# A change to a kernel

A Trainium2 kernel in raw Bass for eight cores. Each change is traced through the code before it is run; then its result is given, and at the end why.

## The inputs

From the reference program:

~~~python
kernel_name = 'mk_dlrm_tower_d1_rec_r8_507c0c'
~~~

The reference program's inputs, by name, type and shape, before any split over the cores:

~~~text
r_dense_x: float32 [2048, 128]
ids: int32 [2048, 26]
tbl_0: float32 [1000, 128]
tbl_1: float32 [1250, 128]
tbl_2: float32 [125000, 128]
tbl_3: float32 [1250, 128]
tbl_4: float32 [1000, 128]
tbl_5: float32 [1250, 128]
tbl_6: float32 [12500, 128]
tbl_7: float32 [1250, 128]
tbl_8: float32 [12500, 128]
tbl_9: float32 [12500, 128]
tbl_10: float32 [12500, 128]
tbl_11: float32 [12500, 128]
tbl_12: float32 [1000, 128]
tbl_13: float32 [1250, 128]
tbl_14: float32 [12500, 128]
tbl_15: float32 [1250, 128]
tbl_16: float32 [1250, 128]
tbl_17: float32 [1000, 128]
tbl_18: float32 [1000, 128]
tbl_19: float32 [12500, 128]
tbl_20: float32 [12500, 128]
tbl_21: float32 [1000, 128]
tbl_22: float32 [1250, 128]
tbl_23: float32 [1250, 128]
tbl_24: float32 [1250, 128]
tbl_25: float32 [1000, 128]
W_top1: float32 [479, 512]
b_top1: float32 [512]
W_top2: float32 [512, 256]
b_top2: float32 [256]
W_top3: float32 [256, 1]
~~~

## The kernel

This version passes the check below.

~~~python
from contextlib import ExitStack
import concourse.bass as bass
from concourse import mybir
F32 = mybir.dt.float32
F32R = mybir.dt.float32r
F16 = mybir.dt.float16
I32 = mybir.dt.int32
ALU = mybir.AluOpType
ACT = mybir.ActivationFunctionType
P = 128
NCORES = 8
NTILE = 2
BLK = NTILE * P
H1, H2 = 512, 256
NH1, NH2 = H1 // P, H2 // P
ROWS = (1000, 1250, 125000, 1250, 1000, 1250, 12500, 1250, 12500, 12500, 12500, 12500, 1000,
        1250, 12500, 1250, 1250, 1000, 1000, 12500, 12500, 1000, 1250, 1250, 1250, 1000)
NF = len(ROWS)
NHOT = 10
HOT = sorted(range(NF), key=lambda f: (ROWS[f], f))[:NHOT]
COLD = [f for f in range(NF) if f not in HOT]
NCOLD = len(COLD)
ORDER = [NF] + COLD + HOT
PITCH = 32
NCH = [-(-ROWS[f] // P) for f in HOT]
CH0 = [sum(NCH[:t]) for t in range(NHOT + 1)]
LOADS = [[0], [1], [2, 3, 4], [5, 6, 7], [8, 9]]
LOAD_OF = {t: n for n, ts in enumerate(LOADS) for t in ts}
PAIR = 2
NPAIR_HOT = NHOT // PAIR
assert NHOT % PAIR == 0
NSPLIT = 3
SPLIT_CH = max(NCH)
NPLACE = 2
PER_BANK = 4
NGROUP = NCOLD // PER_BANK
assert NCOLD % PER_BANK == 0
QUAD = 32
NQ = P // QUAD
SLOT = 64
PER_ZBANK = 512 // SLOT
NZBANK = QUAD // PER_ZBANK
NPART = 2
PART = QUAD // NPART
DOTS = NF
assert 2 * DOTS <= SLOT
NDIRECT = 4
FIRST_DIRECT = NF + 1 - NQ * NDIRECT
NREST = FIRST_DIRECT - 1
assert NREST * NREST <= P
REST, DENSE = NDIRECT, NDIRECT + 1
NSTEP = NDIRECT + 2
NPAIR = NF * (NF + 1) // 2
def direct_feature(j, k):
    return FIRST_DIRECT + NDIRECT * j + k
EARLY = [("O", 0), ("O", 1), ("T", 0, 0), ("O", 2), ("T", 0, 1), ("O", 3), ("T", 0, 2), ("O", 4), ("O", 5),
         ("T", 0, 3), ("O", 6), ("T", 1, 0), ("O", 7), ("T", 1, 1), ("O", 8), ("O", 9)]
LATE = [("T", 1, 2), ("T", 1, 3)]
FILLS = EARLY + LATE
NEARLY = len(EARLY)
FILL_OF = [FILLS.index(("O", t)) for t in range(NHOT)]
ONES_ROW, SIGN_ROW = NHOT, 32
SPREAD_ROWS = SIGN_ROW + NHOT
assert ONES_ROW < SIGN_ROW
def members(g):
    return range(PER_BANK * g, PER_BANK * (g + 1))
def pair_tables(j):
    return range(PAIR * j, PAIR * (j + 1))
def hot_runs(j):
    runs, at = [], 0
    for c in range(max(NCH[t] for t in pair_tables(j))):
        ts = [t for t in pair_tables(j) if c < NCH[t]]
        runs.append((c, ts, at))
        at += len(ts)
    return runs
def cols(s):
    return slice(P * s, P * (s + 1))
def laid_out(**widths):
    at, parts = 0, {}
    for name, width in widths.items():
        parts[name] = slice(at, at + width)
        at += width
    return parts, at
EARLY_PARTS, EARLY_WIDTH = laid_out(ident=P, dense_t=BLK)
WEIGHT_PARTS, WEIGHT_WIDTH = laid_out(w1=NSTEP * H1 - H1, w2=NH1 * H2, w3=NH2, b1=NH1, b2=NH2, w1_dense=H1)
SPREAD_PARTS, SPREAD_WIDTH = laid_out(ids=BLK + 2, weights=NHOT * P // 2)
def last_fill(s):
    return max(n for n, f in enumerate(FILLS) if f[0] == "O" or f[1] == s) + 1
def build(nc, d, cold_tables, out):
    with ExitStack() as ctx:
        def sb(name, shape, dt=F32):
            return ctx.enter_context(nc.sbuf_tensor(name, shape, dt))
        def psum(name):
            return ctx.enter_context(nc.psum_tensor(name, [P, 512], F32))
        def sem(name):
            return ctx.enter_context(nc.semaphore(name))
        ids_lim = sb("ids_lim", [P, NTILE + 2, NCOLD], I32)
        ids_neg = sb("ids_neg", [P, NTILE, NCOLD], I32)
        ids_ok = sb("ids_ok", [P, NTILE, NCOLD], I32)
        hot_load = sb("hot_load_sb", [SPREAD_ROWS, SPREAD_WIDTH], I32)
        hot_lim = hot_load[0:NHOT, SPREAD_PARTS["ids"]]
        spread = hot_load[:, SPREAD_PARTS["weights"]].bitcast(F16).rearrange("r (t p) -> r t p", p=P)
        hot_ids = sb("hot_ids", [SPREAD_ROWS, BLK], F16)
        behind = sb("behind", [P, NHOT, BLK], F16)
        emb = [sb(f"emb{s}", [P, NCOLD, P]) for s in range(NTILE)]
        embT = sb("embT", [P, BLK, PITCH])
        raw = sb("raw", [P, CH0[NHOT], P])
        tab_hi = [sb(f"tab_hi{k}", [P, SPLIT_CH, P], F32R) for k in range(NSPLIT)]
        tab_lo = [sb(f"tab_lo{k}", [P, SPLIT_CH, P], F32R) for k in range(NSPLIT)]
        hot = [sb(f"hot{k}", [P, BLK * max(sum(NCH[t] for t in pair_tables(j)) for j in range(k, NPAIR_HOT, NPLACE))],
                  F32R) for k in range(NPLACE)]
        rest = [emb[s][0:NREST, 0:NREST, :] for s in range(NTILE)]
        early_sb = sb("early_sb", [P, EARLY_WIDTH])
        ident_sb, dense_t = (early_sb[:, EARLY_PARTS[name]] for name in ("ident", "dense_t"))
        z = sb("z", [P, DENSE, BLK])
        weights_sb = sb("weights_sb", [P, WEIGHT_WIDTH])
        w1_sb, w2_sb, w3_sb, b1_sb, b2_sb, w1_dense = (weights_sb[:, WEIGHT_PARTS[name]] for name in
                                                       ("w1", "w2", "w3", "b1", "b2", "w1_dense"))
        w1_sb = w1_sb.rearrange("p (k h) -> p k h", h=H1)
        w2_sb = w2_sb.rearrange("p (m h) -> p m h", h=H2)
        h1 = sb("h1", [P, NH1, BLK])
        h2 = sb("h2", [P, NH2, BLK])
        y = sb("y", [1, BLK])
        tp = [psum(f"tp{k}") for k in range(2)]
        hp = [psum(f"hp{k}") for k in range(2)]
        dots = ctx.enter_context(nc.psum_tensor("dots", [P, QUAD, SLOT], F32))
        zp = [dots[:, PER_ZBANK * k:PER_ZBANK * (k + 1), :].rearrange("p i g -> p (i g)") for k in range(NZBANK)]
        spread_bank = zp + [hp[1]]
        assert NPAIR_HOT <= len(spread_bank)
        def fill_bank(n):
            return (tp + hp)[n % 4] if n < NEARLY else tp[n % 2]
        def layer_bank(s, m):
            return ((hp + tp)[m] if s == 0 else zp[m])[:, 0:P]
        def second_bank(s, n):
            return (hp, tp)[s][n][:, 0:P]
        def out_bank(s):
            return (hp, tp)[s][0][0:1, 0:P]
        def dot_slots(i0, n):
            return dots[:, i0:i0 + n, 0:2 * DOTS].rearrange("p i (e g) -> p i e g", g=DOTS)
        ids_in = sem("ids_in")
        hot_in = sem("hot_in")
        early_in = sem("early_in")
        weights_in = sem("weights_in")
        tables_in = [sem(f"tables_in{n}") for n in range(len(LOADS))]
        dense_put = sem("dense_put")
        pad_zero = sem("pad_zero")
        hot_cleared = sem("hot_cleared")
        clamped = sem("clamped")
        hot_clamped = sem("hot_clamped")
        ids_spread = sem("ids_spread")
        behind_ready = sem("behind_ready")
        table_hi = sem("table_hi")
        table_lo = sem("table_lo")
        hot_made = sem("hot_made")
        gathered = [[sem(f"gathered{s}_{g}") for g in range(NGROUP)] for s in range(NTILE)]
        filled = sem("filled")
        emptied = sem("emptied")
        interacted = [sem(f"interacted{s}") for s in range(NTILE)]
        dots_by_vector = [sem(f"dots_by_vector{s}") for s in range(NTILE)]
        dots_by_scalar = [sem(f"dots_by_scalar{s}") for s in range(NTILE)]
        rest_by_vector = [sem(f"rest_by_vector{s}") for s in range(NTILE)]
        rest_by_scalar = [sem(f"rest_by_scalar{s}") for s in range(NTILE)]
        rest_in = [sem(f"rest_in{s}") for s in range(NTILE)]
        h1_full = [sem(f"h1_full{s}") for s in range(NTILE)]
        h1_ready = [sem(f"h1_ready{s}") for s in range(NTILE)]
        h2_full = [sem(f"h2_full{s}") for s in range(NTILE)]
        h2_ready = [sem(f"h2_ready{s}") for s in range(NTILE)]
        y_full = [sem(f"y_full{s}") for s in range(NTILE)]
        y_ready = sem("y_ready")
        stored = sem("stored")
        def hot_chunk(t, c):
            j = t // PAIR
            at = next(at + ts.index(t) for chunk, ts, at in hot_runs(j) if chunk == c)
            return hot[j % NPLACE][:, BLK * at:BLK * (at + 1)]
        def raw_of(t):
            return raw[:, CH0[t]:CH0[t + 1], :]
        block = ctx.enter_context(nc.Block())
        @block.sync
        def _(sp):
            def load_tables(n):
                chunks = slice(CH0[LOADS[n][0]], CH0[LOADS[n][-1] + 1])
                sp.dma_start(raw[:, chunks, :], d["hot_tables"][:, chunks, :]).then_inc(tables_in[n], 16)
            sp.dma_start(ids_lim[:], d["ids_cold"]).then_inc(ids_in, 16)
            load_tables(0)
            load_tables(1)
            sp.dma_start(early_sb[:], d["early"]).then_inc(early_in, 16)
            for n in range(2, len(LOADS)):
                load_tables(n)
            sp.dma_start(weights_sb[:], d["weights"]).then_inc(weights_in, 16)
            for s in range(NTILE):
                sp.wait_ge(rest_by_vector[s], NPART)
                sp.wait_ge(rest_by_scalar[s], NPART)
                sp.dma_start(z[0:NREST * NREST, REST, cols(s)], rest[s]).then_inc(rest_in[s], 16)
            sp.wait_ge(y_ready, NTILE)
            sp.dma_start(out, y[:]).then_inc(stored, 16)
            sp.wait_ge(stored, 16)
        @block.gpsimd
        def _(pool):
            nc.gpsimd.memset(embT[:, :, NF + 1:PITCH], 0.0).then_inc(pad_zero, 1)
            pool.wait_ge(clamped, 3)
            for s in range(NTILE):
                for n in range(NCOLD):
                    nc.gpsimd.indirect_dma_start(
                        emb[s][:, n, :], None, cold_tables[n],
                        bass.IndirectOffsetOnAxis(ids_ok[:, s, n:n + 1], 0),
                    ).then_inc(gathered[s][n // PER_BANK], 16)
        def place(copy, s, part, quadrants, rest_done, direct_done):
            for c in quadrants:
                row = QUAD * c + PART * part
                last = copy(rest[s][:, :, row:row + PART],
                            dot_slots(PART * part, PART)[QUAD * c:QUAD * c + NREST, :, c % 2, 0:NREST
                                                         ].rearrange("a i b -> a b i"))
            last.then_inc(rest_done, 1)
            for c in quadrants:
                row = P * s + QUAD * c + PART * part
                for j in range(NQ):
                    b = direct_feature(j, 0) - 1
                    last = copy(z[QUAD * j:QUAD * (j + 1), 0:NDIRECT, row:row + PART],
                                dot_slots(PART * part, PART)[QUAD * c:QUAD * (c + 1), :, c % 2, b:b + NDIRECT
                                                             ].rearrange("a i b -> a b i"))
            last.then_inc(direct_done, 1)
        @block.scalar
        def _(act):
            act.dma_start(hot_load[:], d["hot_load"]).then_inc(hot_in, 16)
            def keep_behind(j):
                act.wait_ge(ids_spread, j + 1)
                nc.scalar.copy(behind[:, PAIR * j:PAIR * (j + 1), :],
                               spread_bank[j][:].rearrange("p (t b) -> p t b", b=BLK)).then_inc(behind_ready, 1)
            def make_high(t):
                act.wait_ge(tables_in[LOAD_OF[t]], 16)
                if t >= NSPLIT:
                    act.wait_ge(filled, FILL_OF[t - NSPLIT] + 1)
                nc.scalar.copy(tab_hi[t % NSPLIT][:, 0:NCH[t], :], raw_of(t)).then_inc(table_hi, 1)
            def empty(n):
                act.wait_ge(filled, n + 1)
                bank = fill_bank(n)
                if FILLS[n][0] == "O":
                    nc.scalar.copy(embT[:, :, 1 + NCOLD + FILLS[n][1]], bank[:, 0:BLK]).then_inc(emptied, 1)
                else:
                    _, s, g = FILLS[n]
                    m = members(g)
                    nc.scalar.copy(embT[:, cols(s), 1 + m[0]:2 + m[-1]].rearrange("d b f -> d f b"),
                                   bank[:, 0:P * len(m)].rearrange("d (f b) -> d f b", b=P)).then_inc(emptied, 1)
            def place_dots(s, part):
                act.wait_ge(interacted[s], part + 1)
                place(nc.scalar.copy, s, part, (2, 3), rest_by_scalar[s], dots_by_scalar[s])
            def relu_first(s, m):
                act.wait_ge(h1_full[s], m + 1)
                nc.scalar.activation(h1[:, m, cols(s)], layer_bank(s, m), ACT.Relu, bias=b1_sb[:, m:m + 1]
                                     ).then_inc(h1_ready[s], 1)
            def relu_second(s):
                for n in range(NH2):
                    act.wait_ge(h2_full[s], n + 1)
                    nc.scalar.activation(h2[:, n, cols(s)], second_bank(s, n), ACT.Relu, bias=b2_sb[:, n:n + 1]
                                         ).then_inc(h2_ready[s], 1)
            def output(s):
                act.wait_ge(y_full[s], 1)
                nc.scalar.copy(y[:, cols(s)], out_bank(s)).then_inc(y_ready, 1)
            for j in range(NPAIR_HOT):
                keep_behind(j)
            rounded = 0
            for n in range(NEARLY):
                while rounded < min(NHOT, NSPLIT) and FILL_OF[rounded] - 1 <= n:
                    make_high(rounded)
                    rounded += 1
                empty(n)
                if rounded >= NSPLIT and rounded < NHOT and n >= FILL_OF[rounded - NSPLIT]:
                    make_high(rounded)
                    rounded += 1
            for part in range(NPART):
                place_dots(0, part)
            for n in range(NEARLY, len(FILLS)):
                empty(n)
            for part in range(NPART):
                place_dots(1, part)
            act.wait_ge(weights_in, 16)
            for m in range(NH1):
                relu_first(0, m)
            for m in range(NH1):
                relu_first(1, m)
                if m == 1:
                    relu_second(0)
            output(0)
            relu_second(1)
            output(1)
        @block.vector
        def _(dve):
            nc.vector.memset(hot_ids[:], 1.0).then_inc(hot_cleared, 1)
            dve.wait_ge(ids_in, 16)
            ids_raw = ids_lim[:, 0:NTILE, :]
            rows, top = (ids_lim[:, NTILE + k:NTILE + k + 1, :].broadcast_to([P, NTILE, NCOLD]) for k in range(2))
            nc.vector.scalar_tensor_tensor(out=ids_neg[:], in0=ids_raw, scalar=0, in1=rows,
                                           op0=ALU.is_lt, op1=ALU.mult).then_inc(clamped, 1)
            dve.wait_ge(clamped, 1)
            nc.vector.tensor_tensor(ids_neg[:], ids_raw, ids_neg[:], ALU.add).then_inc(clamped, 1)
            dve.wait_ge(clamped, 2)
            nc.vector.scalar_tensor_tensor(out=ids_ok[:], in0=ids_neg[:], scalar=0, in1=top,
                                           op0=ALU.max, op1=ALU.min).then_inc(clamped, 1)
            dve.wait_ge(hot_in, 16)
            dve.wait_ge(hot_cleared, 1)
            hot_raw, hot_least, hot_top = hot_lim[:, 0:BLK], hot_lim[:, BLK:BLK + 1], hot_lim[:, BLK + 1:BLK + 2]
            nc.vector.tensor_scalar(hot_ids[0:NHOT, :], hot_raw, hot_least, hot_top, ALU.max, ALU.min)
            nc.vector.tensor_scalar(hot_ids[SIGN_ROW:SPREAD_ROWS, :], hot_raw, 0, None, ALU.is_lt
                                    ).then_inc(hot_clamped, 1)
            def make_hot(j):
                dve.wait_ge(behind_ready, j + 1)
                if j >= NPLACE:
                    dve.wait_ge(filled, FILL_OF[PAIR * (j - NPLACE) + PAIR - 1] + 1)
                for c, ts, at in hot_runs(j):
                    last = nc.vector.tensor_scalar(
                        hot[j % NPLACE][:, BLK * at:BLK * (at + len(ts))].rearrange("p (t b) -> p t b", b=BLK),
                        behind[:, ts[0]:ts[-1] + 1, :], float(c), None, ALU.is_equal)
                last.then_inc(hot_made, 1)
            def make_low(t):
                dve.wait_ge(table_hi, t + 1)
                if t >= NSPLIT:
                    dve.wait_ge(filled, FILL_OF[t - NSPLIT] + 1)
                half = NCH[t] // 2
                for c in (slice(0, half), slice(half, NCH[t])):
                    last = nc.vector.tensor_tensor(tab_lo[t % NSPLIT][:, c, :], raw_of(t)[:, c, :],
                                                   tab_hi[t % NSPLIT][:, c, :].bitcast(F32), ALU.subtract)
                last.then_inc(table_lo, 1)
            for j in range(NPAIR_HOT):
                make_hot(j)
                if j == 1:
                    dve.wait_ge(early_in, 16)
                    for s in range(NTILE):
                        nc.vector.tensor_copy(embT[:, cols(s), 0].rearrange("d (h i e) -> d h e i", h=2, e=2),
                                              dense_t[:, cols(s)].rearrange("d (h e i) -> d h e i", h=2, e=2)
                                              ).then_inc(dense_put, 1)
                for t in pair_tables(j):
                    make_low(t)
            for s in range(NTILE):
                for part in range(NPART):
                    dve.wait_ge(interacted[s], part + 1)
                    place(nc.vector.tensor_copy, s, part, (0, 1), rest_by_vector[s], dots_by_vector[s])
        @block.tensor
        def _(pe):
            pe.wait_ge(hot_in, 16)
            pe.wait_ge(hot_clamped, 1)
            for t in range(NHOT):
                j, k = divmod(t, PAIR)
                last = nc.tensor.matmul(spread_bank[j][:, BLK * k:BLK * (k + 1)], spread[:, t, :], hot_ids[:],
                                        start=True, stop=True)
                if k == PAIR - 1:
                    last.then_inc(ids_spread, 1)
            def fill(n):
                bank = fill_bank(n)
                if FILLS[n][0] == "O":
                    t = FILLS[n][1]
                    pe.wait_ge(hot_made, t // PAIR + 1)
                    pe.wait_ge(table_lo, t + 1)
                else:
                    _, s, g = FILLS[n]
                    pe.wait_ge(gathered[s][g], 16 * PER_BANK)
                before = [e for e in range(n) if fill_bank(e) is bank]
                if before:
                    pe.wait_ge(emptied, before[-1] + 1)
                if FILLS[n][0] == "O":
                    for c in range(NCH[t]):
                        nc.tensor.matmul(bank[:, 0:BLK], tab_hi[t % NSPLIT][:, c, :], hot_chunk(t, c),
                                         start=(c == 0), stop=False)
                        last = nc.tensor.matmul(bank[:, 0:BLK], tab_lo[t % NSPLIT][:, c, :], hot_chunk(t, c),
                                                start=False, stop=(c == NCH[t] - 1))
                else:
                    for k, m in enumerate(members(g)):
                        last = nc.tensor.transpose(bank[:, P * k:P * (k + 1)], emb[s][:, m, :], ident_sb)
                last.then_inc(filled, 1)
            def interact(s, part):
                if part == 0:
                    pe.wait_ge(emptied, last_fill(s))
                    pe.wait_ge(dense_put, s + 1)
                if s > 0:
                    pe.wait_ge(dots_by_vector[s - 1], part + 1)
                    pe.wait_ge(dots_by_scalar[s - 1], part + 1)
                for i in range(PART * part, PART * (part + 1)):
                    for h in range(2):
                        b = P * s + 2 * QUAD * h + 2 * i
                        last = nc.tensor.matmul(
                            dot_slots(i, 1)[2 * QUAD * h:2 * QUAD * (h + 1), 0, :, :],
                            embT[:, b:b + 2, :].rearrange("d e f -> d (e f)"), embT[:, b:b + 2, 1:NF + 1],
                            start=True, stop=True)
                last.then_inc(interacted[s], 1)
            def first_layer(s, m):
                columns = slice(P * m, P * (m + 1))
                nc.tensor.matmul(layer_bank(s, m), w1_dense[:, columns], dense_t[:, cols(s)], start=True, stop=False)
                for k in range(NDIRECT):
                    nc.tensor.matmul(layer_bank(s, m), w1_sb[:, k, columns], z[:, k, cols(s)],
                                     start=False, stop=False)
                pe.wait_ge(rest_in[s], 16)
                nc.tensor.matmul(layer_bank(s, m), w1_sb[0:NREST * NREST, REST, columns],
                                 z[0:NREST * NREST, REST, cols(s)], start=False, stop=True).then_inc(h1_full[s], 1)
            def second_layer(s):
                for n in range(NH2):
                    for m in range(NH1):
                        pe.wait_ge(h1_ready[s], m + 1)
                        last = nc.tensor.matmul(second_bank(s, n), w2_sb[:, m, P * n:P * (n + 1)], h1[:, m, cols(s)],
                                                start=(m == 0), stop=(m == NH1 - 1))
                    last.then_inc(h2_full[s], 1)
            def output(s):
                pe.wait_ge(h2_ready[s], NH2)
                for n in range(NH2):
                    last = nc.tensor.matmul(out_bank(s), w3_sb[:, n:n + 1], h2[:, n, cols(s)],
                                            start=(n == 0), stop=(n == NH2 - 1))
                last.then_inc(y_full[s], 1)
            pe.wait_ge(early_in, 16)
            for n in range(NEARLY):
                if n == 3:
                    pe.wait_ge(behind_ready, NPAIR_HOT)
                fill(n)
            pe.wait_ge(pad_zero, 1)
            for part in range(NPART):
                interact(0, part)
            for n in range(NEARLY, len(FILLS)):
                fill(n)
            for part in range(NPART):
                interact(1, part)
            pe.wait_ge(weights_in, 16)
            for m in range(NH1):
                first_layer(0, m)
            pe.wait_ge(dots_by_vector[1], NPART)
            pe.wait_ge(dots_by_scalar[1], NPART)
            first_layer(1, 0)
            first_layer(1, 1)
            second_layer(0)
            first_layer(1, 2)
            output(0)
            first_layer(1, 3)
            second_layer(1)
            output(1)
def pair_row(f, g):
    return f * (2 * NF + 1 - f) // 2 + g - f - 1
def kernel(**inputs):
    import numpy as np
    import concourse.bacc as bacc
    from concourse.bass_utils import run_bass_kernel_spmd
    ids = np.asarray(inputs["ids"])
    dense = np.asarray(inputs["r_dense_x"])
    batch = ids.shape[0]
    assert batch == NCORES * BLK
    w1 = np.asarray(inputs["W_top1"])
    w1_laid = np.zeros((DENSE, P, H1), w1.dtype)
    for j in range(NQ):
        for k in range(NDIRECT):
            b = direct_feature(j, k)
            for a in range(b):
                w1_laid[k, QUAD * j + a] = w1[pair_row(*sorted((ORDER[a], ORDER[b])))]
    for b in range(1, NREST + 1):
        for a in range(b):
            w1_laid[REST, NREST * a + b - 1] = w1[pair_row(*sorted((ORDER[a], ORDER[b])))]
    spread = np.zeros((SPREAD_ROWS, NHOT, P), np.float16)
    for t in range(NHOT):
        spread[t, t] = 1
        spread[ONES_ROW, t] = -NCH[t] * np.arange(P)
        spread[SIGN_ROW + t, t] = ROWS[HOT[t]]
    limit = np.broadcast_to(np.array([[ROWS[f] for f in COLD], [ROWS[f] - 1 for f in COLD]], np.int32), (P, 2, NCOLD))
    hot_limit = np.array([[-ROWS[f], ROWS[f] - 1] for f in HOT], np.int32)
    def whole(parts, width, **arrays):
        laid = np.zeros((P, width), np.float32)
        for name, part in parts.items():
            if name in arrays:
                laid[:, part] = arrays[name]
        return laid
    hot_tables = np.zeros((P, CH0[NHOT], P), np.float32)
    for t, f in enumerate(HOT):
        padded = np.zeros((P * NCH[t], P), np.float32)
        padded[:ROWS[f]] = inputs[f"tbl_{f}"]
        hot_tables[:, CH0[t]:CH0[t + 1]] = padded.reshape(P, NCH[t], P)
    same = {
        "hot_tables": hot_tables,
        "weights": whole(
            WEIGHT_PARTS, WEIGHT_WIDTH,
            w1=w1_laid.transpose(1, 0, 2).reshape(P, -1), w1_dense=w1[NPAIR:],
            w2=np.asarray(inputs["W_top2"]).reshape(NH1, P, H2).transpose(1, 0, 2).reshape(P, -1),
            w3=np.asarray(inputs["W_top3"]).reshape(NH2, P).T,
            b1=np.asarray(inputs["b_top1"]).reshape(NH1, P).T, b2=np.asarray(inputs["b_top2"]).reshape(NH2, P).T),
    }
    for f in COLD:
        same[f"tbl_{f}"] = np.ascontiguousarray(inputs[f"tbl_{f}"])
    in_maps = []
    for core in range(NCORES):
        mine = slice(BLK * core, BLK * (core + 1))
        cold = ids[mine][:, COLD].reshape(NTILE, P, NCOLD).transpose(1, 0, 2)
        hot_load = np.zeros((SPREAD_ROWS, SPREAD_WIDTH), np.int32)
        hot_load[0:NHOT, SPREAD_PARTS["ids"]] = np.concatenate([ids[mine][:, HOT].T, hot_limit], axis=1)
        hot_load[:, SPREAD_PARTS["weights"]] = spread.reshape(SPREAD_ROWS, -1).view(np.int32)
        dense_t = dense[mine].reshape(NTILE, 2, QUAD, 2, P).transpose(4, 0, 1, 3, 2).reshape(P, BLK)
        in_maps.append({
            "ids_cold": np.ascontiguousarray(np.concatenate([cold, limit], axis=1)),
            "hot_load": hot_load,
            "early": whole(EARLY_PARTS, EARLY_WIDTH, ident=np.eye(P), dense_t=dense_t),
            **same,
        })
    nc = bacc.Bacc("TRN2", target_bir_lowering=False, num_devices=NCORES)
    d = {name: nc.dram_tensor(name, a.shape, mybir.dt.from_np(a.dtype), kind="ExternalInput").ap()
         for name, a in in_maps[0].items()}
    out = nc.dram_tensor("out", (1, BLK), F32, kind="ExternalOutput").ap()
    build(nc, d, [d[f"tbl_{f}"] for f in COLD], out)
    r = run_bass_kernel_spmd(nc, in_maps, core_ids=list(range(NCORES)))
    outs = [r.results[core]["out"].reshape(NTILE, 2, 2, QUAD).transpose(0, 1, 3, 2) for core in range(NCORES)]
    return np.concatenate([o.reshape(BLK, 1) for o in outs], axis=0)
~~~

## The check

Each version is built for the chip and then run in the instruction-level simulator with its race detector on. The run must end, and the outputs must be finite and agree with the reference within bounds. A version can fail by a data race, a semaphore race, a deadlock, NaN or inf, wrong values, a read of memory that it has not written, or a refusal by the build. The simulator fills memory that was never written with NaN and refuses most reads of bytes that still belong to an earlier tile.

## Change 1, to the kernel above

~~~diff
--- before.py
+++ after.py
@@ -53,6 +53,7 @@
 NPAIR = NF * (NF + 1) // 2
 def direct_feature(j, k):
     return FIRST_DIRECT + NDIRECT * j + k
+IN_FLIGHT = 4
 EARLY = [("O", 0), ("O", 1), ("T", 0, 0), ("O", 2), ("T", 0, 1), ("O", 3), ("T", 0, 2), ("O", 4), ("O", 5),
          ("T", 0, 3), ("O", 6), ("T", 1, 0), ("O", 7), ("T", 1, 1), ("O", 8), ("O", 9)]
 LATE = [("T", 1, 2), ("T", 1, 3)]
@@ -130,7 +131,7 @@
         def fill_bank(n):
             return (tp + hp)[n % 4] if n < NEARLY else tp[n % 2]
         def layer_bank(s, m):
-            return ((hp + tp)[m] if s == 0 else zp[m])[:, 0:P]
+            return (hp[m % 2] if s == 0 else zp[m])[:, 0:P]
         def second_bank(s, n):
             return (hp, tp)[s][n][:, 0:P]
         def out_bank(s):
@@ -200,6 +201,10 @@
             pool.wait_ge(clamped, 3)
             for s in range(NTILE):
                 for n in range(NCOLD):
+                    i = s * NCOLD + n - IN_FLIGHT
+                    if i >= 0:
+                        ss, nn = divmod(i, NCOLD)
+                        pool.wait_ge(gathered[ss][nn // PER_BANK], 16 * (nn % PER_BANK + 1))
                     nc.gpsimd.indirect_dma_start(
                         emb[s][:, n, :], None, cold_tables[n],
                         bass.IndirectOffsetOnAxis(ids_ok[:, s, n:n + 1], 0),
@@ -269,18 +274,20 @@
                     rounded += 1
             for part in range(NPART):
                 place_dots(0, part)
-            for n in range(NEARLY, len(FILLS)):
-                empty(n)
+            empty(NEARLY)
+            act.wait_ge(weights_in, 16)
+            relu_first(0, 0)
+            relu_first(0, 1)
+            empty(NEARLY + 1)
+            relu_first(0, 2)
+            relu_first(0, 3)
             for part in range(NPART):
                 place_dots(1, part)
-            act.wait_ge(weights_in, 16)
-            for m in range(NH1):
-                relu_first(0, m)
-            for m in range(NH1):
+            relu_second(0)
+            relu_first(1, 0)
+            output(0)
+            for m in range(1, NH1):
                 relu_first(1, m)
-                if m == 1:
-                    relu_second(0)
-            output(0)
             relu_second(1)
             output(1)
         @block.vector
@@ -383,6 +390,8 @@
                 last.then_inc(interacted[s], 1)
             def first_layer(s, m):
                 columns = slice(P * m, P * (m + 1))
+                if s == 0 and m >= 2:
+                    pe.wait_ge(h1_ready[0], m - 1)
                 nc.tensor.matmul(layer_bank(s, m), w1_dense[:, columns], dense_t[:, cols(s)], start=True, stop=False)
                 for k in range(NDIRECT):
                     nc.tensor.matmul(layer_bank(s, m), w1_sb[:, k, columns], z[:, k, cols(s)],
@@ -411,21 +420,24 @@
             pe.wait_ge(pad_zero, 1)
             for part in range(NPART):
                 interact(0, part)
-            for n in range(NEARLY, len(FILLS)):
-                fill(n)
+            fill(NEARLY)
+            pe.wait_ge(weights_in, 16)
+            pe.wait_ge(dots_by_vector[0], NPART)
+            pe.wait_ge(dots_by_scalar[0], NPART)
+            first_layer(0, 0)
+            first_layer(0, 1)
+            fill(NEARLY + 1)
+            first_layer(0, 2)
+            first_layer(0, 3)
             for part in range(NPART):
                 interact(1, part)
-            pe.wait_ge(weights_in, 16)
-            for m in range(NH1):
-                first_layer(0, m)
+            second_layer(0)
             pe.wait_ge(dots_by_vector[1], NPART)
             pe.wait_ge(dots_by_scalar[1], NPART)
             first_layer(1, 0)
-            first_layer(1, 1)
-            second_layer(0)
-            first_layer(1, 2)
             output(0)
-            first_layer(1, 3)
+            for m in range(1, NH1):
+                first_layer(1, m)
             second_layer(1)
             output(1)
 def pair_row(f, g):
~~~

### Trace

1. The hunks, in order.
- `IN_FLIGHT = 4` is a new constant.
- `layer_bank(0, m)` becomes `hp[m % 2]`. Tile 0's four first-layer groups now use banks hp0, hp1, hp0, hp1 instead of hp0, hp1, tp0, tp1.
- The gpsimd loop gets waits on `gathered[ss][nn // PER_BANK]` for values 16, 32, 48, 64.
- The scalar stream interleaves `empty(16)`, `empty(17)` and the four `relu_first(0, m)`. It moves `relu_second(0)` after `place_dots(1, ..)` and `output(0)` after `relu_first(1, 0)`.
- `first_layer` waits on `h1_ready[0]` for m = 2, 3.
- The tensor stream has the matching order, plus waits on `dots_by_vector[0]` and `dots_by_scalar[0]`.

2. Gather loop by hand. NCOLD = 16, so i = 16s + n - 4.
- s=0, n=0..3: i is negative and there is no wait. Four indirect DMAs are issued, each with `.then_inc(gathered[s][n // PER_BANK], 16)`, all on `gathered[0][0]`.
- n=4: i=0, a wait for `gathered[0][0]` >= 16.
- n=5, 6, 7: waits for >= 32, 48, 64.
- s=1, n=2: i=14, `gathered[0][3]` >= 48.
- s=1, n=15: i=27, ss=1, nn=11, `gathered[1][2]` >= 64.
Every index is in range. The last four gathers (28..31) are awaited only by the tensor engine, at 64.

3. Can the wait at n=4 be met by different increments? Gathers 0, 1, 2 and 3 are all in flight and all add to `gathered[0][0]`. Each DMA's 16 is made of one +1 from each of up to 16 SDMA engines. The Trainium skill's DMA page says that completion is not FIFO. It also says that with two DMAs in flight on one semaphore, an intermediate threshold can pass on the later DMA's increments. The value 16 can be gather 0 complete, or eight engines of gather 0 and eight of gather 1. The same holds at 32 and 48. Only 64 is unambiguous, because nothing else adds to that semaphore.

4. Does some other line order gathers 0..3 among themselves? The only earlier wait in the loop is `pool.wait_ge(clamped, 3)`, and gathers 0..3 go out back to back. Sharing the gpsimd queue does not order their increments on the one semaphore. So the intermediate waits are ambiguous. They guard no data: each gather writes its own `emb[s][:, n, :]`, and the tensor engine still waits for `16 * PER_BANK`. Values cannot change from this. What remains is a semaphore race in form, at the first wait of the loop.

5. Can the throttle deadlock? Each awaited gather was issued four trips earlier, and gathers wait for no consumer. It cannot.

6. Bank hp0 before `first_layer(0, 0)`. The last fills on hp0 and hp1 are n=14 and n=15. `interact(0, 0)` waits for `emptied` >= `last_fill(0)` = 16, so both were drained. Fill 16 goes to tp0 after `emptied` >= 13, and fill 17 to tp1 after >= 14. These closed.

7. Tile 0's z. `first_layer(0, 0)` now follows waits for `dots_by_vector[0]` and `dots_by_scalar[0]` >= 2, which cover the direct rows. `pe.wait_ge(rest_in[s], 16)` covers REST. `weights_in` is awaited first on both engines.

8. Reuse of hp within the first layer. m=2 waits `h1_ready[0]` >= 1, so `relu_first(0, 0)` has read hp0. m=3 waits >= 2, so hp1 is free. Both hold.

9. Reuse of hp by `second_layer(0)`, where `second_bank(0, n)` is hp[n]. For n=0, m=0 it waits `h1_ready[0]` >= 1, then writes hp0 with `start=True`. hp0 now holds the group of m=2, read by `relu_first(0, 2)`, whose increment makes `h1_ready[0]` 3. Does an intervening wait cover it? Between them the tensor engine runs `interact(1, 0)` and `interact(1, 1)`, which wait `emptied` >= 18, `dense_put` >= 2 and the tile-0 dots semaphores. On ScalarE, `empty(17)` is before `relu_first(0, 2)`, so `emptied` = 18 says nothing about that read. The dots of tile 0 are earlier still.

10. So the m=0 and m=1 matmuls of `second_layer(0)` write hp0 with no order against ScalarE's read of hp0. Only m=2 waits for >= 3. In time, 64 interaction matmuls probably let the read finish, but no semaphore says so. This is a PSUM data race. The n=1 group on hp1 follows the wait for 4 and is safe.

11. Cross-engine order. ScalarE's `relu_first(0, 0..1)` is met by the tensor engine before fill 17. `rest_in[0]` comes from SP after the tile-0 places, which precede these on both copying engines. Then `place_dots(1)`, `relu_second(0)`, `relu_first(1, 0)` and `output(0)` match the tensor order second, first(1,0), output, first(1,1..3). No cycle appears.

12. Remaining banks. `layer_bank(1, m)` is zp[m], after `dots_by_*[1]` >= 2. `output(0)` writes hp0 after `h2_ready[0]` >= 2. `second_layer(1)` uses tp0 and tp1, both drained by `emptied` >= 18. All operands keep their kinds, and no SBUF is added.

13. Weighing. Two faults stand: the intermediate waits on a semaphore shared by four unordered gathers (step 3), and the unordered reuse of hp0 (step 9). Both are independent of values. The gather wait is met near the start, before any interaction, while the hp0 conflict comes near the end. The forecast is a semaphore race first. The data race is the alternative, should gathers of one queue be taken as ordered.

Verdict before the run: it fails with a semaphore race (chance of passing: 5 in 100).

### Result

The version failed with a semaphore race.

~~~text
SemaphoreRace: Pool (I-87) waits for semaphore $119 gathered0_0 >= 16, which can be met by Pool (I-75) (incremented it to 16) and also by Pool (I-84) (incremented it to 64): on hardware the wait may pass after either.
~~~

## Trying a fix

Step 3 found this: I-87 is the n=4 wait for gathered0_0 >= 16, and I-75 and I-84 are among its four unordered gathers. Each window slot needs its own semaphore. Step 9's hp0 overwrite also needs h1_ready[0] at 3.

~~~diff
--- before.py
+++ after.py
@@ -154,5 +154,5 @@
         table_lo = sem("table_lo")
         hot_made = sem("hot_made")
-        gathered = [[sem(f"gathered{s}_{g}") for g in range(NGROUP)] for s in range(NTILE)]
+        gathered = [[sem(f"gathered{s}_{k}") for k in range(IN_FLIGHT)] for s in range(NTILE)]
         filled = sem("filled")
         emptied = sem("emptied")
@@ -205,9 +205,9 @@
                     if i >= 0:
                         ss, nn = divmod(i, NCOLD)
-                        pool.wait_ge(gathered[ss][nn // PER_BANK], 16 * (nn % PER_BANK + 1))
+                        pool.wait_ge(gathered[ss][nn % IN_FLIGHT], 16 * (nn // IN_FLIGHT + 1))
                     nc.gpsimd.indirect_dma_start(
                         emb[s][:, n, :], None, cold_tables[n],
                         bass.IndirectOffsetOnAxis(ids_ok[:, s, n:n + 1], 0),
-                    ).then_inc(gathered[s][n // PER_BANK], 16)
+                    ).then_inc(gathered[s][n % IN_FLIGHT], 16)
         def place(copy, s, part, quadrants, rest_done, direct_done):
             for c in quadrants:
@@ -360,5 +360,6 @@
                 else:
                     _, s, g = FILLS[n]
-                    pe.wait_ge(gathered[s][g], 16 * PER_BANK)
+                    for m in members(g):
+                        pe.wait_ge(gathered[s][m % IN_FLIGHT], 16 * (m // IN_FLIGHT + 1))
                 before = [e for e in range(n) if fill_bank(e) is bank]
                 if before:
@@ -432,4 +433,5 @@
             for part in range(NPART):
                 interact(1, part)
+            pe.wait_ge(h1_ready[0], NH1 - 1)
             second_layer(0)
             pe.wait_ge(dots_by_vector[1], NPART)
~~~

Gather n+4 reuses gather n's semaphore only after Pool has awaited it, so every count has one meaning. The tensor engine's four waits per fill stay safe because later increments follow the counted ones. Eight gather semaphores remain. The wait for 3 puts relu_first(0, 2) before hp0 is rewritten, and ScalarE reaches it before any dependence on second_layer(0). An unlisted race elsewhere in the reordered streams is the main risk. Chance of passing: 91 in 100.

The patched version passed the check.

The patched version passed; it was not run on a chip. The patch cures the gather race and keeps the window of four. "Each window slot needs its own semaphore" is too strong: by the code, a wait at n=4 for 64 on `gathered[0][0]`, and likewise once per later group, would also be unambiguous, with coarser waits. The `h1_ready[0]` wait closes the hp0 gap by the code, but no run tested it alone.

## Why change 1 failed

The rule is the Trainium skill's DMA page: two DMAs in flight on one semaphore can fill each other's intermediate counts, and queue order is not completion order. The original kernel shared its increments too, but waited only for `16 * PER_BANK` = 64, the full total.

The wait added by the change only limits how many gathers are in flight. Each gather writes its own `emb[s][:, n, :]`, and in the failing version the tensor engine still waits for 64. An early pass on a chip therefore loosens the limit but gives no stale data (not run).

The trace in hindsight. The forecast of the failure was right, and step 3 decided it.

Step 4 is false in "The only earlier wait in the loop is `pool.wait_ge(clamped, 3)`": that wait stands before both loops, and the first four trips (n=0 to 3, where i is negative) contain none. The conclusion holds.

The failing run settles the first fault only. The second, `second_layer(0)` writing hp0 while `relu_first(0, 2)` may still read it, appears in no message. By the code it is real: the m=0 and m=1 matmuls wait for 1 and 2, and that read raises the count to 3. The patched version waits for `NH1 - 1` = 3 before `second_layer(0)`. Its pass shows no remaining fault there, but not that the check would have reported the gap.

To carry over. When a change adds a wait for part of a count on a semaphore that several DMAs in flight share, check that nothing but the intended DMAs can reach that value. A wait for the full total may be sound where an intermediate one is not.
